# A change to a kernel

A Trainium2 kernel in raw Bass. Each change is traced through the code before it is run; then its result is given, and at the end why.

## The inputs

The reference program's inputs, by name, type and shape:

~~~text
x: float32 [100000, 128]
src: int32 [50000]
dst: int32 [50000]
L0_gnn_W1l: float32 [128, 128]
L0_gnn_b1l: float32 [128]
L0_gnn_W1r: float32 [128, 128]
L0_gnn_W2l: float32 [128, 128]
L0_gnn_b2l: float32 [128]
L0_gnn_W2r: float32 [128, 128]
L1_gnn_W1l: float32 [128, 256]
L1_gnn_b1: float32 [256]
L1_gnn_W1r: float32 [128, 256]
L1_gnn_W2l: float32 [256, 256]
L1_gnn_b2: float32 [256]
L1_gnn_W2r: float32 [256, 256]
L1_gnn_W3l: float32 [256, 128]
L1_gnn_b3: float32 [128]
L1_gnn_W3r: float32 [256, 128]
~~~

## The kernel

This version passes the check below. Parts that the changes do not touch are left out, as marked.

~~~python
from contextlib import ExitStack
import concourse.bass as bass
from concourse import mybir
ALU = mybir.AluOpType
ACT = mybir.ActivationFunctionType
F32 = mybir.dt.float32
F32R = mybir.dt.float32r
I32 = mybir.dt.int32
P = 128
T = 4
GROUP = P * T
EPS = 1e-5
NOWHERE = 1 << 28
RING = 32
LEAD = 6
PHASES = 6
BEHIND, AHEAD = 12, 5
class Counter:
    def __init__(self, sem, step=1):
        self.sem, self.step, self.base = sem, step, 0
# ... lines 21 to 24 left out
class Program:
    def __init__(self, nc, ctx, n_nodes, n_edges):
        self.nc, self.ctx, self.N, self.E = nc, ctx, n_nodes, n_edges
        self.groups = -(-n_nodes // GROUP)
        self.etiles = -(-n_edges // P)
        self.slots = self.groups * T
        self.names = {}
        self.stage = "all"
    def counter(self, name, step=1):
        if name not in self.names:
            self.names[name] = Counter(self.ctx.enter_context(self.nc.semaphore(name)), step)
        return self.names[name]
    def sb(self, ctx, name, shape, dt=F32):
        return ctx.enter_context(self.nc.sbuf_tensor(f"{name}_{self.stage}", shape, dt))
    def ps(self, ctx, name, shape=(P, 512), dt=F32):
        return ctx.enter_context(self.nc.psum_tensor(f"{name}_{self.stage}", list(shape), dt))
def constants(pr):
    nc = pr.nc
    c = pr.ctx
    pr.ident = pr.sb(c, "ident", [P, P])
    pr.ones = pr.sb(c, "ones", [1, P])
    pr.one_col = pr.sb(c, "one_col", [P, 1])
    pr.two_rows = pr.sb(c, "two_rows", [P, P], F32R)
    s_zero, s_ident, s_ones = pr.counter("ident_zeroed"), pr.counter("ident_ready"), pr.counter("ones_ready")
    with nc.Block() as block:
        @block.gpsimd
        def _(pool):
            pool.memset(pr.ident[:, :], 0.0).then_inc(s_zero.sem, 1)
            pool.memset(pr.ones[:, :], 1.0).then_inc(s_ones.sem, 1)
            pool.wait_ge(s_zero.sem, 1)
            pool.affine_select(out=pr.ident[:, :], in_=pr.ident[:, :], compare_op=ALU.not_equal, fill=1.0,
# ... lines 56 to 62 stand in the diff
    C += -C % 8
    full = E // C
    rest = E - full * C
    rows_full, rest_q = E // P, E % P
    J2 = 2 * pr.groups
    pr.t_src = pr.sb(pr.ctx, "t_src", [P, J2], I32)
    pr.t_out = pr.sb(pr.ctx, "t_out", [P, J2], I32)
    pr.t_dst = pr.sb(pr.ctx, "t_dst", [P, J2])
    pr.t_rec = pr.sb(pr.ctx, "t_rec", [P, J2])
    rec_dram = nc.dram_tensor("rec_scratch", [P * C], F32, kind="Internal").ap()
    assert 2 * pr.groups >= J + 1, "two edge tiles a group, and one to spare"
# ... lines 74 to 79 stand in the diff
        d_prev = pr.sb(c, "d_prev", [P, C], I32)
        d_next = pr.sb(c, "d_next", [P, C], I32)
        pos = pr.sb(c, "pos", [P, C])
        flag = pr.sb(c, "flag", [P, C])
        first = pr.sb(c, "first", [P, C])
        last = pr.sb(c, "last", [P, C])
        key = pr.sb(c, "key", [P, C])
        rows = pr.sb(c, "rows", [1, 4 * P])
        carry = pr.sb(c, "carry", [P, 2])
        r_src = pr.sb(c, "r_src", [P, RB, P], I32)
        r_dst = pr.sb(c, "r_dst", [P, RB, P], I32)
        r_srcf = pr.sb(c, "r_srcf", [P, RB, P])
        r_dstf = pr.sb(c, "r_dstf", [P, RB, P])
        r_rec = pr.sb(c, "r_rec", [P, RB, P])
        r_end = pr.sb(c, "r_end", [P, RB, P])
# ... lines 95 to 100 stand in the diff
        block = c.enter_context(nc.Block())
        @block.gpsimd
        def _(pool):
# ... lines 104 to 132 stand in the diff
            for b in range(RB):
                n = min(P, J - b * P)
# ... lines 135 to 140 stand in the diff
            def step(ins, k):
                ins.then_inc(s_v.sem, 1)
# ... lines 143 to 151 stand in the diff
            step(v.tensor_tensor(key[:, :], flag[:, :], pos[:, :], ALU.mult), 2)
            step(v.tensor_tensor_scan(first[:, :], key[:, :], key[:, :], 0.0, ALU.max, ALU.max), 3)
            step(v.tensor_tensor(flag[:, :], d_here[:, :], d_next[:, :], ALU.is_equal), 4)
            step(v.scalar_tensor_tensor(out=key[:, :], in0=flag[:, :], scalar=float(1 << 20),
                                        in1=pos[:, :], op0=ALU.mult, op1=ALU.add), 5)
            step(v.tensor_tensor_scan(last[:, ::-1], key[:, ::-1], key[:, ::-1], float(1 << 22),
                                      ALU.min, ALU.min), 6)
            v.wait_ge(s_pe.sem, 2)
            step(v.tensor_copy(rows[:, 0:2 * P], pc[0:1, 0:2 * P]), 7)
            step(v.tensor_tensor_scan(rows[:, 2 * P:3 * P], rows[:, 0:P], rows[:, 0:P], 0.0,
                                      ALU.max, ALU.max), 8)
            step(v.tensor_tensor_scan(rows[:, 4 * P - 1:3 * P - 1:-1], rows[:, 2 * P - 1:P - 1:-1],
# ... lines 164 to 166 left out
            step(v.tensor_scalar(rows[:, P:2 * P], rows[:, P:2 * P], float(1 << 22), None, ALU.add), 12)
            step(v.tensor_copy(rows[:, P:2 * P - 1], rows[:, 3 * P + 1:4 * P]), 13)
            v.wait_ge(s_pe.sem, 4)
            step(v.tensor_copy(carry[:, :], pc[:, 2 * P:2 * P + 2]), 14)
            step(v.tensor_scalar(first[:, :], first[:, :], carry[:, 0:1], None, ALU.max), 15)
            step(v.tensor_scalar(last[:, :], last[:, :], carry[:, 1:2], None, ALU.min), 16)
            step(v.scalar_tensor_tensor(out=flag[:, :], in0=last[:, :], scalar=1.0, in1=first[:, :],
                                        op0=ALU.add, op1=ALU.subtract), 17)
            step(v.tensor_scalar(flag[:, :], flag[:, :], 1.0, None, ALU.max), 18)
            step(v.reciprocal(key[:, :], flag[:, :]), K_REC)
            step(v.tensor_copy(r_srcf[:, :, :], r_src[:, :, :]), 20)
            step(v.tensor_copy(r_dstf[:, :, :], r_dst[:, :, :]), 21)
            step(v.memset(r_end[:, :, :], 0.0), 22)
            step(v.tensor_tensor(r_end[:, :, 0:P - 1], r_dst[:, :, 0:P - 1], r_dst[:, :, 1:P],
# ... lines 181 to 186 stand in the diff
                step(v.tensor_copy(table[:, :], pt[bank][:, 0:J2]), 25 + n)
# ... lines 188 to 193 stand in the diff
            pe.wait_ge(s_v.sem, 13)
            for n in range(2):
                pe.matmul(pc[:, 2 * P + n:2 * P + n + 1], rows[:, n * P:(n + 1) * P], pr.ones[:, 0:1],
                          start=True, stop=True).then_inc(s_pe.sem, 1)
            pe.wait_ge(s_v.sem, 24)
            pe.wait_ge(s_rec.sem, 16 * (1 + RB))
            for bank, tile in enumerate((r_srcf, r_dstf, r_rec, r_out)):
                for b in range(RB):
                    n = min(P, J2 - b * P)
                    mm = pe.transpose(pt[bank][:, b * P:b * P + n], tile[0:n, b, :], pr.ident[0:n, 0:n])
            mm.then_inc(s_pe.sem, 1)
K_REC = 19
FIRSTS, EXTRAS = T, 3
WINDOWS = FIRSTS + EXTRAS
PLACES = WINDOWS + 1
def window_tables(pr):
    nc, J, G, S = pr.nc, pr.etiles, pr.groups, pr.slots
    WB = max(n for n in range(1, P + 1) if G % n == 0)
    B = G // WB
    RB = -(-2 * G // P)
# ... lines 214 to 219 left out
    pr.t_win2 = pr.sb(c0, "t_win", [P, G * WINDOWS])
    t_win = pr.t_win2[:, :].rearrange("p (g n) -> p g n", n=WINDOWS)
    pr.t_slot = pr.sb(c0, "t_slot", [1, G * PLACES], I32)
    pr.odd = pr.sb(c0, "odd", [1, 1], I32)
    pr.iota = pr.sb(c0, "iota", [P, P])
    with ExitStack() as c:
# ... lines 226 to 237 left out
        before = pr.sb(c, "w_before", [WB, B, T + 1])
# ... lines 239 to 245 left out
        at = pr.sb(c, "w_at", [WB, B, WINDOWS], I32)
# ... lines 247 to 251 left out
        s_i, s_v, s_pe = pr.counter("win_iota"), pr.counter("win_dve"), pr.counter("win_pe")
        s_d, s_g, s_s = pr.counter("win_dram", 16), pr.counter("win_got", 16), pr.counter("win_slots", 16)
        s_m, s_x = pr.counter("win_slot_mod"), pr.counter("win_banks")
        block = c.enter_context(nc.Block())
# ... lines 256 to 259 left out
        def _(pool):
            pool.iota(pr.iota[:, :], pattern=[[1, P]], base=0, channel_multiplier=0,
                      allow_small_or_imprecise_dtypes=True)
            pool.iota(turn[:, :, :, :], pattern=[[0, B], [1, EXTRAS], [0, T]], base=0, channel_multiplier=0,
                      allow_small_or_imprecise_dtypes=True)
            pool.iota(inner[:, :, :, :], pattern=[[0, B], [0, EXTRAS], [1, T]], base=0, channel_multiplier=0,
                      allow_small_or_imprecise_dtypes=True)
            pool.iota(tile[:, :, :], pattern=[[T * WB, B], [1, T]], base=0, channel_multiplier=T,
                      allow_small_or_imprecise_dtypes=True).then_inc(s_i.sem, 1)
            pool.wait_ge(s_v.sem, LAST)
            pool.wait_ge(s_d.sem, 16)
            for n in range(NW):
                pool.indirect_dma_start(got[:, n, :], None, dst_dram,
                                        bass.IndirectOffsetOnAxis(ap=at[:, n // WINDOWS, n % WINDOWS:n % WINDOWS + 1],
                                                                  axis=0),
                                        bounds_check=RB * P - 1, oob_is_err=False).then_inc(s_g.sem, 16)
        @block.sync
        def _(sp):
            sp.dma_start(dst_dram.rearrange("(b p) q -> p b q", p=P), pr.dst_rows[:, :, :]).then_inc(s_d.sem, 16)
            sp.wait_ge(s_m.sem, 2)
            sp.dma_start(slot_dram.rearrange("(b p) s -> p b s", p=WB), slot[:, :, :]).then_inc(s_s.sem, 16)
            sp.wait_ge(s_s.sem, 16)
            sp.dma_start(pr.t_slot[:, :], slot_dram.rearrange("(a i) s -> a (i s)", a=1)).then_inc(s_s.sem, 16)
            sp.wait_ge(s_s.sem, 32)
        @block.tensor
        def _(pe):
            for b in range(RB):
                n = min(P, J2 - b * P)
                mm = pe.matmul(p_first[0:WB, b * P:b * P + n], pr.dst_rows[0:n, b, 0:1].to_broadcast([n, WB]),
                               pr.ident[0:n, 0:n], start=True, stop=True)
            mm.then_inc(s_pe.sem, 1)
            pe.wait_ge(s_v.sem, LAST)
            pe.matmul(p_bad[0:1, 0:1], bad_sum[:, :], pr.one_col[0:WB, :], start=True, stop=True).then_inc(s_pe.sem, 1)
            pe.wait_ge(s_x.sem, NW)
            for n in range(NW):
                mm = pe.transpose(p_win[n // PER][:, (n % PER) * WB:(n % PER + 1) * WB], got[:, n, :],
                                  pr.ident[0:WB, 0:WB])
            mm.then_inc(s_pe.sem, 1)
        @block.vector
        def _(v):
            steps = []
            def step(ins):
                steps.append(ins)
                ins.then_inc(s_v.sem, 1)
# ... lines 304 to 314 left out
            v.wait_ge(s_pe.sem, 1)
# ... lines 316 to 353 left out
            for n in range(EXTRAS - 1):
                step(v.scalar_tensor_tensor(out=column_of[:, :, 0], in0=column_of[:, :, n + 1], scalar=float(T ** (n + 1)),
                                            in1=column_of[:, :, 0], op0=ALU.mult, op1=ALU.add))
            v.tensor_copy(slot[:, :, WINDOWS], column_of[:, :, 0]).then_inc(s_m.sem, 1)
            v.wait_ge(s_g.sem, 16 * NW)
            for n in range(NW):
                b, w = n // WINDOWS, n % WINDOWS
                v.tensor_scalar(got[:, n, :], got[:, n, :], base[:, b, w:w + 1], None,
                                ALU.subtract).then_inc(s_x.sem, 1)
            v.wait_ge(s_pe.sem, 3)
            v.tensor_copy(pr.odd[:, :], p_bad[0:1, 0:1])
# ... lines 365 to 457 stand in the diff
    if not isinstance(k, int) or k > 0:
        eng.wait_ge(counter.sem, counter.at(k))
class At:
    def __init__(self, off, reg=None):
        self.off, self.reg = off, reg
    def n(self, more=0, times=1):
        at = (self.off + more) * times
        return at if self.reg is None else self.reg * (PHASES * times) + at
    def slot(self, depth):
        return self.off % depth
    def turn(self, depth):
        at = self.off // depth
# ... lines 470 to 474 left out
def phased(pr, eng, step):
# ... lines 476 to 478 left out
    turns = (G - LEAD - PHASES) // PHASES
# ... lines 480 to 490 left out
def narrow_pass(pr, cv):
    nc, G = pr.nc, pr.groups
    kt, fo = cv["w"], P
# ... lines 494 to 502 left out
    C = 2 if split else 1
    with ExitStack() as c:
# ... lines 505 to 516 left out
        if norm:
# ... lines 518 to 523 left out
            shift = pr.sb(c, "m_shift", [P, 2, T])
            eps = pr.sb(c, "m_eps", [P, 1])
            held_v = pr.sb(c, "m_held_v", [P, 1])
        if flat is None:
            turned = [pr.ps(c, f"m_turned{i}") for i in range(2)]
# ... lines 529 to 542 left out
        block = c.enter_context(nc.Block())
# ... lines 544 to 558 left out
        def _(sp):
# ... lines 560 to 595 left out
        def _(pool):
# ... lines 597 to 605 left out
            def mix(g):
# ... lines 607 to 609 left out
                pool.tensor_tensor(total[:, s, :, :], total[:, s, :, :], res_in[:, s, :, :],
                                   ALU.add).then_inc(s_mixed.sem, 1)
            def add_bias(g):
                s = g.slot(2)
                wait(pool, res_here[s], g.turn(2) + 1)
                pool.tensor_tensor(res_in[:, s, :, :], res_in[:, s, :, :],
                                   cv["bias"][:, :].unsqueeze(1).to_broadcast([P, T, P]),
                                   ALU.add).then_inc(s_biased.sem, 1)
# ... lines 618 to 635 left out
        def _(pe):
# ... lines 637 to 655 left out
            def places(g):
                _, at = nc.values_load_multi_w_load_instructions(
# ... lines 658 to 665 left out
            def multiply(g, at, u):
# ... lines 667 to 682 left out
                for t in range(2 * u, 2 * u + 2):
                    to = product[s][:, t * C * fo:(t * C + 1) * fo]
# ... lines 685 to 724 left out
        def _(act):
            def take_numbers(p):
                act.activation(e_idx[:, p.slot(D), :], pr.t_src[:, bass.ds(p.n(0, 2), 2)],
                               ACT.Copy).then_inc(s_index.sem, 1)
# ... lines 729 to 733 left out
            def nodes_full(g):
                s = g.slot(2)
                for k in range(kt):
# ... lines 737 to 739 left out
                    act.activation(t_full[:, s, k, :], turned[(s * kt + k) % 2][:, :], FUNC).then_inc(s_full.sem, 1)
            def to_ring(p):
                wait(act, s_eproduct, p.n(1))
                for a in range(2):
                    at = (p.n(0, 2) + a) % RING
                    ins = act.activation(ring[:, bass.ds(at * (C * fo), fo)], e_product[:, a * fo:(a + 1) * fo],
                                         ACT.Copy, scale=pr.t_rec[:, bass.ds(p.n(0, 2) + a, 1)])
                ins.then_inc(s_ringhi.sem if split else s_ring.sem, 1)
            def low_part(g):
# ... lines 749 to 751 left out
                act.activation(part[:, s, :, :], halves(s)[:, :, 1, :], ACT.Copy).then_inc(s_part.sem, 1)
            def deviation(g):
                wait(act, s_meanvar, g.n(1))
                s = g.slot(2)
                act.activation(std[:, s, :], mean_var[:, s, :, 1], ACT.Sqrt, bias=eps[:, :]).then_inc(s_std.sem, 1)
            def normalise(g):
# ... lines 758 to 760 left out
                for t in range(T - shared):
                    if shared and t == T - shared - 1:
                        wait(act, s_rest, g.n(1))
                    ins = act.activation(rows_out[:, s, t, :], total[:, s, t, :], ACT.Identity,
                                         scale=rstd[:, s, t:t + 1], bias=shift[:, s, t:t + 1])
                ins.then_inc(s_normed.sem, 1)
# ... lines 767 to 799 left out
        def _(v):
# ... lines 801 to 807 left out
            def add_up(g):
# ... lines 809 to 811 left out
                if norm:
                    wait(v, s_normed, g.n(-1))
                    if split:
                        wait(v, s_part, g.n(1))
                        v.tensor_tensor(total[:, s, :, :], high, part[:, s, :, :], ALU.add).then_inc(s_sum.sem, 1)
                    else:
# ... lines 818 to 821 left out
                        v.tensor_tensor(total[:, s, :, :], high, res_in[:, s, :, :], ALU.add).then_inc(s_sum.sem, 1)
                else:
                    wait(v, stored[s], g.turn(2))
                    if split:
                        wait(v, s_part, g.n(1))
                        v.tensor_tensor(rows_out[:, s, :, :], high, part[:, s, :, :], ALU.add).then_inc(s_sum.sem, 1)
                    else:
                        v.tensor_tensor(rows_out[:, s, :, :], high,
                                        cv["bias"][:, :].unsqueeze(1).to_broadcast([P, T, fo]),
                                        ALU.add).then_inc(s_sum.sem, 1)
            def ring_low(p):
                wait(v, s_ringhi, p.n(1))
                for a in range(2):
                    at = ((p.n(0, 2) + a) % RING) * (C * fo)
                    ins = v.scalar_tensor_tensor(out=ring[:, bass.ds(at + fo, fo)],
# ... lines 837 to 841 left out
            def moments(g):
                s = g.slot(2)
                wait(v, s_total, g.n(1))
                for t in range(T):
                    ins = v.bn_stats(stats[:, s, t, :], total[:, s, t, :])
                ins.then_inc(s_stats.sem, 1)
            def aggregate(g):
# ... lines 849 to 851 left out
                for t in range(T):
                    ins = v.bn_aggr(mean_var[:, s, t, :], stats[:, s, t, :])
# ... lines 854 to 863 left out
            def normalise_rest(g):
# ... lines 865 to 867 left out
                for t in range(T - shared, T):
                    ins = v.tensor_scalar(rows_out[:, s, t, :], total[:, s, t, :], mean_var[:, s, t, 0:1],
# ... lines 870 to 941 left out
def wide_pass(pr, cv):
    nc, G = pr.nc, pr.groups
    kt, fo = cv["w"], cv["f_out"]
# ... lines 945 to 949 left out
    with ExitStack() as c:
# ... lines 951 to 961 left out
        turned = [pr.ps(c, f"f_turned{i}") for i in range(2)]
# ... lines 963 to 972 left out
        block = c.enter_context(nc.Block())
# ... lines 974 to 988 left out
        def _(sp):
            def load_rows(g):
                wait(sp, s_turned, g.n(-1, kt))
                sp.dma_start(rows_in[:, g.slot(2), :, :], view(h, g, kt * P)).then_inc(rows_here[g.slot(2)].sem, 16)
            def store(g):
                wait(sp, s_sum, g.n(1, U))
                if is_last(g):
                    wait(sp, stored[1 - g.slot(2)], G // 2)
                sp.dma_start(view(out, g, fo), rows_out[:, g.slot(2), :, :]).then_inc(stored[g.slot(2)].sem, 16)
            def step(g, p):
                if g is None:
                    if p.off < 3:
                        load_rows(p)
                    return
                if g.reg is not None or g.off + 3 < G:
                    load_rows(g.plus(3))
                if has(g, 1):
                    store(g.plus(-1))
            phased(pr, sp, step)
            store(At(G - 1))
            for s in range(2):
                wait(sp, stored[s], G // 2)
        @block.gpsimd
        def _(pool):
            bound = pool.to_reg(pr.N - 1)
            def mark():
                return pool.tensor_tensor(held[:, :], pr.ones[:, 0:1], pr.ones[:, 0:1], ALU.mult)
            def gather(p):
                s = p.slot(D)
                for a in range(2):
                    pool.indirect_dma_start(e_rows[:, s, a, :], None, h,
                                            bass.IndirectOffsetOnAxis(ap=e_idx[:, s, a:a + 1], axis=0),
                                            bounds_check=bound, oob_is_err=False).then_inc(gathered[s].sem, 16)
            def step(g, p):
                if p is not None and (p.reg is not None or p.off + D < G):
                    wait(pool, s_index, p.n(D + 1))
                    wait(pool, s_held, p.n(1))
                    mark().then_inc(s_held.sem, 1)
                    gather(p.plus(D))
            mark().then_inc(s_held.sem, 1)
            for p in range(D):
                wait(pool, s_index, p + 1)
                gather(At(p))
            phased(pr, pool, step)
        @block.tensor
        def _(pe):
# ... lines 1035 to 1063 left out
            def multiply(g, at, u):
# ... lines 1065 to 1084 left out
                if u == 1:
                    wait(pe, s_onehot, g.n(0, 2) + 2)
                    for n in range(FIRSTS, WINDOWS):
                        to = bank[:, bass.ds(at[n + EXTRAS] * fo, fo)]
# ... lines 1089 to 1092 left out
            def project(p):
# ... lines 1094 to 1096 left out
                for a in range(2):
                    to = e_product[:, a * fo:(a + 1) * fo]
# ... lines 1099 to 1122 left out
        def _(act):
# ... lines 1124 to 1138 left out
            def ring_hi(p):
                wait(act, s_eproduct, p.n(1))
                for a in range(2):
                    ins = act.activation(ring[:, bass.ds(place(p, a), fo)], e_product[:, a * fo:(a + 1) * fo],
# ... lines 1143 to 1160 left out
        def _(v):
# ... lines 1162 to 1182 left out
            def add_up(g, u):
# ... lines 1184 to 1188 left out
                frm = product[s][:, u * per * fo:(u + 1) * per * fo].rearrange("p (t f) -> p t f", f=fo)
                v.tensor_tensor(rows_out[:, s, here, :], frm, cv["bias"][:, :].unsqueeze(1).to_broadcast([P, per, fo]),
                                ALU.add).then_inc(s_sum.sem, 1)
            def ring_lo(p):
                wait(v, s_ringhi, p.n(1))
                for a in range(2):
                    ins = v.scalar_tensor_tensor(out=ring[:, bass.ds(place(p, a) + fo, fo)],
# ... lines 1196 to 1239 left out
def dense_pass(pr, cv):
    nc, G = pr.nc, pr.groups
    kt, fo = cv["w"], cv["f_out"]
    U = fo // P
    per = T // U
    h, out, res, relu = cv["h"], cv["out"], cv.get("res"), cv["relu"]
    with ExitStack() as c:
# ... lines 1247 to 1251 left out
        turned = [pr.ps(c, f"turned{i}") for i in range(2)]
        product = [pr.ps(c, f"product{i}") for i in range(4)]
        s_in = [pr.counter(f"rows_in{i}", 16) for i in range(2)]
        s_res = [pr.counter(f"res_in{i}", 16) for i in range(2)]
        s_t, s_hi, s_lo = pr.counter("turned_ready"), pr.counter("hi_ready"), pr.counter("lo_ready")
        s_mm, s_sum, s_out = pr.counter("product_ready"), pr.counter("biased"), pr.counter("rows_ready")
        s_st = [pr.counter(f"stored{i}", 16) for i in range(2)]
        block = c.enter_context(nc.Block())
# ... lines 1260 to 1273 left out
        def _(sp):
            def load(g, s, first):
                if not first:
                    sp.wait_ge(s_t.sem, s_t.at((g - 1) * kt))
                sp.dma_start(rows_in[:, s, :, :], view(h, g, kt * P)).then_inc(s_in[s].sem, 16)
                if res is not None:
                    if not first:
                        sp.wait_ge(s_out.sem, s_out.at((g - 1) * U))
                    sp.dma_start(res_in[:, s, :, :], view(res, g, fo)).then_inc(s_res[s].sem, 16)
            def store(g, s):
                sp.wait_ge(s_out.sem, s_out.at((g + 1) * U))
# ... lines 1285 to 1303 left out
        def _(pe):
            def transposes(g, i, s):
                pe.wait_ge(s_in[s].sem, s_in[s].at(i + 1))
# ... lines 1307 to 1315 left out
            def products(g, i, s):
                pe.wait_ge(s_lo.sem, s_lo.at((g + 1) * kt))
                for u in range(U):
                    n = g * U + u
                    bank = product[(s * U + u) % 4]
                    if not (isinstance(g, int) and g * U + u < 2 * U):
                        pe.wait_ge(s_out.sem, s_out.at(n - 2 * U + 1))
                    for tt in range(per):
                        t = u * per + tt
                        to = bank[:, tt * fo:(tt + 1) * fo]
# ... lines 1326 to 1345 left out
        def _(act):
            def body(g, s, first):
                for k in range(kt):
                    n = g * kt + k
                    act.wait_ge(s_t.sem, s_t.at(n + 1))
                    if not first and k == 0:
                        act.wait_ge(s_mm.sem, s_mm.at((g - 1) * U))
                    act.activation(t_hi[:, s, k, :], turned[(s * kt + k) % 2][:, :],
                                   ACT.Relu if relu else ACT.Copy).then_inc(s_hi.sem, 1)
            each(act, body)
        @block.vector
        def _(v):
            def halves(g, s):
                for k in range(kt):
                    n = g * kt + k
                    v.wait_ge(s_hi.sem, s_hi.at(n + 1))
                    v.scalar_tensor_tensor(out=t_lo[:, s, k, :], in0=turned[(s * kt + k) % 2][:, :],
                                           scalar=0.0, in1=t_hi[:, s, k, :].bitcast(F32),
                                           op0=ALU.max if relu else ALU.add,
                                           op1=ALU.subtract).then_inc(s_lo.sem, 1)
            def sums(g, i, s, first):
                for u in range(U):
# ... lines 1368 to 1371 left out
                    to = rows_out[:, s, u * per:(u + 1) * per, :]
                    frm = product[(s * U + u) % 4][:, :].rearrange("p (t f) -> p t f", f=fo)
                    bias = cv["bias"][:, :].unsqueeze(1).to_broadcast([P, per, fo])
                    if res is None:
                        v.tensor_tensor(to, frm, bias, ALU.add).then_inc(s_out.sem, 1)
                    else:
                        v.tensor_tensor(to, frm, bias, ALU.add).then_inc(s_sum.sem, 1)
                        v.wait_ge(s_sum.sem, s_sum.at(n + 1))
                        v.wait_ge(s_res[s].sem, s_res[s].at(i + 1))
                        v.tensor_tensor(to, to, res_in[:, s, u * per:(u + 1) * per, :],
                                        ALU.add).then_inc(s_out.sem, 1)
# ... lines 1383 to 1404 left out
def edge_pass(pr, cv):
    nc, J = pr.nc, pr.etiles
    kt, fo = cv["w"], cv["f_out"]
    h, out, relu = cv["h"], cv["out"], cv["relu"]
    with ExitStack() as c:
# ... lines 1410 to 1423 left out
        s_v, s_pe, s_held = pr.counter("e_dve"), pr.counter("e_pe"), pr.counter("e_held")
        block = c.enter_context(nc.Block())
        @block.gpsimd
        def _(pool):
            def carrier(n):
                pool.wait_ge(s_held.sem, s_held.at(n))
                pool.tensor_tensor(held[:, :], pr.ones[:, 0:1], pr.ones[:, 0:1], ALU.mult).then_inc(s_held.sem, 1)
            bound = pool.to_reg(pr.N - 1)
            pool.tensor_tensor(held[:, :], pr.ones[:, 0:1], pr.ones[:, 0:1], ALU.mult).then_inc(s_held.sem, 1)
# ... lines 1433 to 1435 left out
            def add():
                pool.indirect_dma_start(out, bass.IndirectOffsetOnAxis(ap=i_out[:, :], axis=0), proj[:, :], None,
                                        bounds_check=bound, oob_is_err=False,
                                        compute_op=ALU.add).then_inc(s_add.sem, 16)
# ... lines 1440 to 1453 left out
        def _(v):
            def tile(j, first):
# ... lines 1456 to 1466 left out
                v.wait_ge(s_pe.sem, s_pe.at(3 * j + 1))
                v.tensor_scalar(same[:, :], p_dst[:, 0:P], dcol[:, :], None, ALU.is_equal).then_inc(s_v.sem, 1)
                v.wait_ge(s_pe.sem, s_pe.at(3 * j + 2))
                v.tensor_copy(sums[:, :, :].rearrange("p k n -> p (k n)"), p_sum[:, 0:kt * P]).then_inc(s_v.sem, 1)
                v.wait_ge(s_pe.sem, s_pe.at(3 * j + 3))
# ... lines 1472 to 1476 left out
        def _(pe):
            with pe.Fori(0, J) as j:
                pe.wait_ge(s_idx.sem, s_idx.at(j + 1))
                pe.matmul(p_dst[:, 0:P], dcol[:, :].to_broadcast([P, P]), pr.ident[:, :], start=True,
                          stop=True).then_inc(s_pe.sem, 1)
                pe.wait_ge(s_v.sem, s_v.at(4 * j + 2))
                for k in range(kt):
                    mm = pe.matmul(p_sum[:, k * P:(k + 1) * P], scaled[:, k * P:(k + 1) * P], same[:, :],
                                   start=True, stop=True)
                mm.then_inc(s_pe.sem, 1)
                pe.wait_ge(s_v.sem, s_v.at(4 * j + 3))
                for k in range(kt):
                    mm = pe.matmul(p_out[:, 0:fo], sums[:, k, :], cv["l32"][:, k, :], start=(k == 0),
                                   stop=(k == kt - 1))
                mm.then_inc(s_pe.sem, 1)
# ... lines 1492 to 1497 left out
def norm_pass(pr, frm, to):
    nc, G = pr.nc, pr.groups
    with ExitStack() as c:
        rows = pr.sb(c, "n_rows", [P, 2, T, P])
        done = pr.sb(c, "n_done", [P, 2, T, P])
# ... lines 1503 to 1507 left out
        s_in = [pr.counter(f"n_in{i}", 16) for i in range(2)]
        s_st = [pr.counter(f"n_st{i}", 16) for i in range(2)]
        s_eps, s_bn, s_mv, s_sd, s_rs, s_y = [pr.counter(x) for x in ("n_eps", "n_bn", "n_mv", "n_sd", "n_rs", "n_y")]
        block = c.enter_context(nc.Block())
# ... lines 1512 to 1522 left out
        def _(sp):
            def load(g, i, s):
                if not (isinstance(i, int) and i == 0):
                    sp.wait_ge(s_y.sem, s_y.at(g - 1))
                sp.dma_start(rows[:, s, :, :], view(frm, g)).then_inc(s_in[s].sem, 16)
            each(sp, load)
        @block.scalar
        def _(act):
            act.wait_ge(s_eps.sem, s_eps.at(1))
            def body(g, i, s):
                act.wait_ge(s_mv.sem, s_mv.at(g + 1))
                act.activation(std[:, s, :, 0], mv[:, s, :, 1], ACT.Sqrt, bias=eps[:, :]).then_inc(s_sd.sem, 1)
                act.wait_ge(s_y.sem, s_y.at(g + 1))
                if isinstance(g, int) and g == G - 1:
                    act.wait_ge(s_st[1 - s].sem, s_st[1 - s].at(G // 2))
                act.dma_start(view(to, g), done[:, s, :, :]).then_inc(s_st[s].sem, 16)
            each(act, body)
            for s in range(2):
                act.wait_ge(s_st[s].sem, s_st[s].at(G // 2))
        @block.vector
        def _(v):
            v.memset(eps[:, :], EPS).then_inc(s_eps.sem, 1)
            def body(g, i, s):
                v.wait_ge(s_in[s].sem, s_in[s].at(i + 1))
                for t in range(T):
                    ins = v.bn_stats(stats[:, s, t, :], rows[:, s, t, :])
                ins.then_inc(s_bn.sem, 1)
                v.wait_ge(s_bn.sem, s_bn.at(g + 1))
                v.memset(rstd[:, s, :, 0], 0.0)
                for t in range(T):
                    ins = v.bn_aggr(mv[:, s, t, :], stats[:, s, t, :])
                ins.then_inc(s_mv.sem, 1)
                v.wait_ge(s_sd.sem, s_sd.at(g + 1))
                v.reciprocal(rstd[:, s, :, 0], std[:, s, :, 0]).then_inc(s_rs.sem, 1)
                v.wait_ge(s_rs.sem, s_rs.at(g + 1))
                if not (isinstance(i, int) and i == 0):
                    v.wait_ge(s_st[s].sem, s_st[s].at(i))
                for t in range(T):
                    ins = v.tensor_scalar(done[:, s, t, :], rows[:, s, t, :], mv[:, s, t, 0:1], rstd[:, s, t, :],
                                          ALU.subtract, ALU.mult)
                ins.then_inc(s_y.sem, 1)
            each(v, body)
# ... lines 1565 to 1570 left out
def build(nc, x, src, dst, a_wl1, a_b1, a_wr1, a_wl2, a_b2, a_wr2, b_wl1, b_b1, b_wr1, b_wl2, b_b2, b_wr2,
          b_wl3, b_b3, b_wr3, out, x_flat):
    N = x.shape[0]
    def scratch(name, width):
        return nc.dram_tensor(name, [N, width], F32, kind="Internal").ap()
    h1, o1, x1 = scratch("h1", 128), scratch("o1", 128), scratch("x1", 128)
    g1, g2, o2 = scratch("g1", 256), scratch("g2", 256), scratch("o2", 128)
    with ExitStack() as ctx:
        pr = Program(nc, ctx, N, src.shape[0])
        convs = [
            dict(name="a1", h=x, out=h1, relu=False, w=1, f_out=128, turned=True, flat=x_flat, split=True, Wl=a_wl1, Wr=a_wr1, b=a_b1),
            dict(name="a2", h=h1, out=o1, relu=True, w=1, f_out=128, turned=True, Wl=a_wl2, Wr=a_wr2, b=a_b2,
                 res=x),
            dict(name="b1", h=x1, out=g1, relu=False, w=1, f_out=256, turned=False, Wl=b_wl1, Wr=b_wr1, b=b_b1),
            dict(name="b2", h=g1, out=g2, relu=True, w=2, f_out=256, turned=False, Wl=b_wl2, Wr=b_wr2, b=b_b2),
            dict(name="b3", h=g2, out=o2, relu=True, w=2, f_out=128, turned=False, biased=True, Wl=b_wl3, Wr=b_wr3, b=b_b3,
# ... lines 1587 to 1595 stand in the diff
            for cv in convs:
                pr.stage = cv["name"]
                one_pass = narrow_pass if cv["f_out"] == P else wide_pass
                one_pass(pr, dict(cv, out={"a2": x1, "b3": out}.get(cv["name"], cv["out"])))
        with nc.Else():
            for cv in convs:
                pr.stage = "general_" + cv["name"]
                dense_pass(pr, cv)
                edge_pass(pr, cv)
                if cv["name"] == "a2":
                    norm_pass(pr, o1, x1)
                if cv["name"] == "b3":
# ... lines 1608 to 1611 left out
def kernel(**inputs):
# ... lines 1613 to 1618 left out
    for name in _INS:
        a = _np.ascontiguousarray(inputs[name])
        arrays[f"in_{name}_dram"] = a
        args.append(nc.dram_tensor(f"in_{name}_dram", a.shape, _mybir.dt.from_np(a.dtype), kind="ExternalInput").ap())
    shape = inputs["x"].shape
    args.append(nc.dram_tensor("out_0_dram", shape, F32, kind="ExternalOutput").ap())
    arrays["in_x_flat_dram"] = _np.ascontiguousarray(_np.asarray(inputs["x"]).T)
    args.append(nc.dram_tensor("in_x_flat_dram", shape[::-1], F32, kind="ExternalInput").ap())
# ... lines 1627 to 1629 left out
~~~

## The check

Each version is built for the chip and then run in the instruction-level simulator with its race detector on. The run must end, and the outputs must be finite and agree with the reference within bounds. A version can fail by a data race, a semaphore race, a deadlock, NaN or inf, wrong values, a read of memory that it has not written, or a refusal by the build. The simulator fills memory that was never written with NaN and refuses most reads of bytes that still belong to an earlier tile.

## Change 1, to the kernel above

~~~diff
--- before.py
+++ after.py
@@ -56,7 +56,109 @@
                                base=0, pattern=[[-1, P]], channel_multiplier=1).then_inc(s_ident.sem, 1)
             pool.wait_ge(s_ident.sem, 1)
             pool.wait_ge(s_ones.sem, 1)
-def edge_tables(pr, src, dst):
+class Weights:
+    def __init__(self, pr, convs):
+        self.pr, self.convs = pr, convs
+        for cv in convs:
+            n = cv["name"]
+            kt, fo = cv["w"], cv["f_out"]
+            cv["l32"] = pr.sb(pr.ctx, f"{n}_l32", [P, kt, fo])
+            cv["r2"] = pr.sb(pr.ctx, f"{n}_r2", [P, kt, 2, fo], F32R)
+            cv["r_hi"], cv["r_lo"] = cv["r2"][:, :, 0, :], cv["r2"][:, :, 1, :]
+            cv["bias"] = pr.sb(pr.ctx, f"{n}_bias", [P, fo])
+            cv["r32"] = pr.sb(pr.ctx, f"{n}_r32", [P, kt, fo])
+            if fo > P:
+                cv["l2"] = pr.sb(pr.ctx, f"{n}_l2", [P, kt, 2, fo], F32R)
+            else:
+                cv["bias_row"] = pr.sb(pr.ctx, f"{n}_bias_row", [P, T, P], F32R)
+    def scratch(self, c):
+        pr, convs = self.pr, self.convs
+        self.raws = pr.sb(c, "w_raw", [P, len(convs), 2, 512])
+        self.brows = pr.sb(c, "b_row", [2, len(convs), 256])
+        self.b_hi = pr.sb(c, "b_hi", [2, P], F32R)
+        self.b_lo = pr.sb(c, "b_lo", [2, P])
+        self.zero = pr.sb(c, "b_zero", [P, T, P])
+        self.some = pr.sb(c, "b_some", [2, P])
+        self.turned = pr.ps(c, "w_turned")
+        self.spread = [pr.ps(c, f"w_spread{i}") for i in range(2)]
+        self.s_in = [pr.counter(f"w_loaded{i}", 16) for i in range(len(convs))]
+        self.s_pe, self.s_out, self.s_mid = pr.counter("w_turned"), pr.counter("w_done"), pr.counter("w_mid")
+        self.s_zero = pr.counter("w_zero")
+    def sides(self, i):
+        cv = self.convs[i]
+        n = cv["w"] * cv["f_out"]
+        if not cv["turned"]:
+            return self.raws[:, i, 0, 0:n], self.raws[:, i, 1, 0:n]
+        return self.turned[:, 2 * i * P:(2 * i + 1) * P], self.turned[:, (2 * i + 1) * P:(2 * i + 2) * P]
+    def spread_bias(self, i):
+        fo = self.convs[i]["f_out"]
+        at = sum(cv["f_out"] for cv in self.convs[0:i])
+        return self.spread[at // 512][:, at % 512:at % 512 + fo]
+    def loads(self, sp):
+        for i, cv in enumerate(self.convs):
+            kt, fo = cv["w"], cv["f_out"]
+            raw, brow = self.raws[:, i, :, :], self.brows[:, i, :]
+            for m, key in enumerate(("Wl", "Wr")):
+                if cv["turned"]:
+                    sp.dma_start(raw[:, m, 0:P], cv[key]).then_inc(self.s_in[i].sem, 16)
+                else:
+                    sp.dma_start(raw[:, m, 0:kt * fo].rearrange("p (k n) -> p k n", k=kt),
+                                 cv[key].rearrange("(k p) n -> p k n", p=P)).then_inc(self.s_in[i].sem, 16)
+            for n in range(2):
+                sp.dma_start(brow[n:n + 1, 0:fo], cv["b"].rearrange("(a n) -> a n", a=1)).then_inc(self.s_in[i].sem, 16)
+    def turns(self, pe):
+        for i, cv in enumerate(self.convs):
+            pe.wait_ge(self.s_in[i].sem, 64)
+            if cv["turned"]:
+                for m in range(2):
+                    pe.transpose(self.sides(i)[m], self.raws[:, i, m, 0:P], self.pr.ident[:, :])
+            pe.matmul(self.spread_bias(i), self.pr.ones[:, :], self.brows[0:1, i, 0:cv["f_out"]], start=True,
+                      stop=True).then_inc(self.s_pe.sem, 1)
+    def copies(self, act):
+        act.wait_ge(self.s_zero.sem, 1)
+        for i, cv in enumerate(self.convs):
+            act.wait_ge(self.s_pe.sem, i + 1)
+            act.wait_ge(self.s_in[i].sem, 64)
+            left, right = [t.rearrange("p (k n) -> p k n", k=cv["w"]) for t in self.sides(i)]
+            act.activation(cv["l32"][:, :, :], left, ACT.Copy)
+            act.activation(cv["r32"][:, :, :], right, ACT.Copy)
+            act.activation(cv["bias"][:, :], self.spread_bias(i), ACT.Copy)
+            if "l2" in cv:
+                act.activation(cv["l2"][:, :, 0, :], left, ACT.Copy)
+            else:
+                act.activation(cv["bias_row"][:, :, :], self.zero[:, :, :], ACT.Copy)
+            act.activation(cv["r2"][:, :, 0, :], right, ACT.Copy).then_inc(self.s_out.sem, 1)
+    def clears(self, v):
+        v.memset(self.some[:, :], 1.0)
+        v.memset(self.zero[:, :, :], 0.0).then_inc(self.s_zero.sem, 1)
+        v.wait_ge(self.s_zero.sem, 1)
+        v.tensor_copy(self.pr.two_rows[:, :], self.zero[:, 0, :]).then_inc(self.s_zero.sem, 1)
+        v.wait_ge(self.s_zero.sem, 2)
+        v.tensor_copy(self.pr.two_rows[0:2, :], self.some[:, :])
+    def low_parts(self, v):
+        done = 0
+        for i, cv in enumerate(self.convs):
+            v.wait_ge(self.s_out.sem, i + 1)
+            v.tensor_tensor(cv["r2"][:, :, 1, :], cv["r32"][:, :, :], cv["r2"][:, :, 0, :].bitcast(F32), ALU.subtract)
+            if "l2" in cv:
+                v.tensor_tensor(cv["l2"][:, :, 1, :], cv["l32"][:, :, :], cv["l2"][:, :, 0, :].bitcast(F32), ALU.subtract)
+                continue
+            brow = self.brows[:, i, 0:P]
+            v.tensor_copy(self.b_hi[:, :], brow).then_inc(self.s_mid.sem, 1)
+            v.wait_ge(self.s_mid.sem, done + 1)
+            v.tensor_tensor(self.b_lo[:, :], brow, self.b_hi[:, :].bitcast(F32), ALU.subtract).then_inc(self.s_mid.sem, 1)
+            v.wait_ge(self.s_mid.sem, done + 2)
+            v.tensor_scalar(self.b_lo[:, :], self.b_lo[:, :], self.pr.ident[0:2, 1:2], None,
+                            ALU.mult).then_inc(self.s_mid.sem, 1)
+            v.wait_ge(self.s_mid.sem, done + 3)
+            for n in range(T):
+                ins = v.scalar_tensor_tensor(out=cv["bias_row"][0:2, n, :], in0=self.b_hi[:, :].bitcast(F32),
+                                             scalar=self.pr.ident[0:2, 0:1], in1=self.b_lo[:, :],
+                                             op0=ALU.mult, op1=ALU.add)
+            ins.then_inc(self.s_mid.sem, 1)
+            v.wait_ge(self.s_mid.sem, done + 4)
+            done += 4
+def edge_tables(pr, src, dst, convs):
     nc, E = pr.nc, pr.E
     J = pr.etiles
     C = -(-E // P)
@@ -74,6 +176,7 @@
     src1, dst1 = src, dst
     RB = -(-2 * pr.groups // P)
     rec_view = rec_dram
+    weights = Weights(pr, convs)
     pr.dst_rows = pr.sb(pr.ctx, "dst_rows", [P, RB, P])
     with ExitStack() as c:
         d_here = pr.sb(c, "d_here", [P, C], I32)
@@ -95,6 +198,7 @@
         r_out = pr.sb(c, "r_out", [P, RB, P])
         pt = [pr.ps(c, f"pt{i}") for i in range(4)]
         pc = pr.ps(c, "pc")
+        weights.scratch(c)
         s_fill, s_load, s_pos = pr.counter("tab_filled"), pr.counter("tab_loaded", 16), pr.counter("tab_pos")
         s_rows = pr.counter("dst_rows_kept")
         s_v, s_pe, s_rec = pr.counter("tab_dve"), pr.counter("tab_pe"), pr.counter("tab_rec", 16)
@@ -104,29 +208,24 @@
             pool.iota(pos[:, :], pattern=[[1, C]], base=0, channel_multiplier=C,
                       allow_small_or_imprecise_dtypes=True).then_inc(s_pos.sem, 1)
         n_loads = []
+        def load(eng, to, frm):
+            eng.dma_start(to, frm).then_inc(s_load.sem, 16)
+            n_loads.append(1)
         @block.sync
         def _(sp):
-            sp.wait_ge(s_fill.sem, 5)
-            def load(to, frm):
-                sp.dma_start(to, frm).then_inc(s_load.sem, 16)
-                n_loads.append(1)
+            sp.wait_ge(s_fill.sem, 3)
             def scan_layout(tile, shift):
                 lo = 1 if shift < 0 else 0
                 if shift < 0:
-                    load(tile[0:1, 1:C], dst1[0:C - 1].rearrange("(a n) -> a n", a=1))
+                    load(sp, tile[0:1, 1:C], dst1[0:C - 1].rearrange("(a n) -> a n", a=1))
                 a, b = lo, full
-                load(tile[a:b, :], dst1[a * C + shift:b * C + shift].rearrange("(p n) -> p n", n=C))
+                load(sp, tile[a:b, :], dst1[a * C + shift:b * C + shift].rearrange("(p n) -> p n", n=C))
                 left = rest - max(shift, 0)
-                load(tile[full:full + 1, 0:left],
+                load(sp, tile[full:full + 1, 0:left],
                      dst1[full * C + shift:full * C + shift + left].rearrange("(a n) -> a n", a=1))
             for tile, shift in ((d_here, 0), (d_prev, -1), (d_next, 1)):
                 scan_layout(tile, shift)
-            for tile, arr in ((r_src, src1), (r_dst, dst1)):
-                for b in range(RB):
-                    n = min(P, rows_full - b * P)
-                    load(tile[0:n, b, :], arr[b * P * P:(b * P + n) * P].rearrange("(p n) -> p n", n=P))
-                b, p = rows_full // P, rows_full % P
-                load(tile[p:p + 1, b, 0:rest_q], arr[rows_full * P:E].rearrange("(a n) -> a n", a=1))
+            weights.loads(sp)
             sp.wait_ge(s_v.sem, K_REC)
             sp.dma_start(rec_view.rearrange("(p n) -> p n", n=C), key[:, :]).then_inc(s_rec.sem, 16)
             sp.wait_ge(s_rec.sem, 16)
@@ -135,6 +234,16 @@
                 sp.dma_start(r_rec[0:n, b, :],
                              rec_view[b * P * P:(b * P + n) * P].rearrange("(p n) -> p n", n=P)
                              ).then_inc(s_rec.sem, 16)
+        @block.scalar
+        def _(act):
+            act.wait_ge(s_fill.sem, 5)
+            for tile, arr in ((r_src, src1), (r_dst, dst1)):
+                for b in range(RB):
+                    n = min(P, rows_full - b * P)
+                    load(act, tile[0:n, b, :], arr[b * P * P:(b * P + n) * P].rearrange("(p n) -> p n", n=P))
+                b, p = rows_full // P, rows_full % P
+                load(act, tile[p:p + 1, b, 0:rest_q], arr[rows_full * P:E].rearrange("(a n) -> a n", a=1))
+            weights.copies(act)
         N_LOADS = len(n_loads)
         @block.vector
         def _(v):
@@ -143,9 +252,10 @@
                 v.wait_ge(s_v.sem, k)
             for tile in (d_here, d_prev, d_next):
                 v.memset(tile[:, :], -1).then_inc(s_fill.sem, 1)
-            v.memset(r_rec[:, :, :], 0.0)
             v.memset(r_src[:, :, :], 0).then_inc(s_fill.sem, 1)
             v.memset(r_dst[:, :, :], NOWHERE).then_inc(s_fill.sem, 1)
+            v.memset(r_rec[:, :, :], 0.0)
+            weights.clears(v)
             v.wait_ge(s_load.sem, 16 * N_LOADS)
             v.wait_ge(s_pos.sem, 1)
             step(v.tensor_tensor(flag[:, :], d_here[:, :], d_prev[:, :], ALU.not_equal), 1)
@@ -181,6 +291,7 @@
                                  ALU.is_equal), 23)
             step(v.scalar_tensor_tensor(out=r_out[:, :, :], in0=r_end[:, :, :], scalar=float(NOWHERE),
                                         in1=r_dstf[:, :, :], op0=ALU.mult, op1=ALU.add), 24)
+            weights.low_parts(v)
             v.wait_ge(s_rec.sem, 16 * (1 + RB))
             v.wait_ge(s_pe.sem, 5)
             for n, (table, bank) in enumerate(((pr.t_src, 0), (pr.t_dst, 1), (pr.t_rec, 2), (pr.t_out, 3))):
@@ -188,6 +299,7 @@
             v.tensor_copy(pr.dst_rows[:, :, :], r_dstf[:, :, :]).then_inc(s_rows.sem, 1)
         @block.tensor
         def _(pe):
+            weights.turns(pe)
             pe.wait_ge(s_v.sem, 6)
             pe.matmul(pc[0:1, 0:P], first[:, C - 1:C], pr.ident[:, :], start=True, stop=True).then_inc(s_pe.sem, 1)
             pe.matmul(pc[0:1, P:2 * P], last[:, 0:1], pr.ident[:, :], start=True, stop=True).then_inc(s_pe.sem, 1)
@@ -365,93 +477,6 @@
             for n in range(NW):
                 v.tensor_copy(t_win[:, (n // WINDOWS) * WB:(n // WINDOWS + 1) * WB, n % WINDOWS],
                               p_win[n // PER][:, (n % PER) * WB:(n % PER + 1) * WB])
-def weights(pr, convs):
-    nc = pr.nc
-    for cv in convs:
-        n = cv["name"]
-        kt, fo = cv["w"], cv["f_out"]
-        cv["l32"] = pr.sb(pr.ctx, f"{n}_l32", [P, kt, fo])
-        cv["l2"] = pr.sb(pr.ctx, f"{n}_l2", [P, kt, 2, fo], F32R)
-        cv["r2"] = pr.sb(pr.ctx, f"{n}_r2", [P, kt, 2, fo], F32R)
-        cv["r_hi"], cv["r_lo"] = cv["r2"][:, :, 0, :], cv["r2"][:, :, 1, :]
-        cv["bias"] = pr.sb(pr.ctx, f"{n}_bias", [P, fo])
-        cv["r32"] = pr.sb(pr.ctx, f"{n}_r32", [P, kt, fo])
-        cv["bias_row"] = pr.sb(pr.ctx, f"{n}_bias_row", [P, T, P], F32R)
-    with ExitStack() as c:
-        raws = pr.sb(c, "w_raw", [P, len(convs), 2, 512])
-        brows = pr.sb(c, "b_row", [2, len(convs), 256])
-        b_hi = pr.sb(c, "b_hi", [2, P], F32R)
-        b_lo = pr.sb(c, "b_lo", [2, P])
-        zero = pr.sb(c, "b_zero", [P, T, P])
-        r32 = pr.sb(c, "w_r32", [P, 2, 512])
-        pw = [pr.ps(c, f"pw{i}") for i in range(2)]
-        pbias = pr.ps(c, "pbias")
-        s_in = [pr.counter(f"w_loaded{i}", 16) for i in range(len(convs))]
-        s_pe, s_out, s_mid = pr.counter("w_turned"), pr.counter("w_done"), pr.counter("w_mid")
-        block = c.enter_context(nc.Block())
-        @block.sync
-        def _(sp):
-            for i, cv in enumerate(convs):
-                kt, fo = cv["w"], cv["f_out"]
-                raw, brow = raws[:, i, :, :], brows[:, i, :]
-                for m, key in enumerate(("Wl", "Wr")):
-                    to = raw[:, m, 0:kt * fo].rearrange("p (k n) -> p k n", k=kt)
-                    if cv["turned"]:
-                        sp.dma_start(raw[:, m, 0:P], cv[key]).then_inc(s_in[i].sem, 16)
-                    else:
-                        sp.dma_start(to, cv[key].rearrange("(k p) n -> p k n", p=P)).then_inc(s_in[i].sem, 16)
-                for n in range(2):
-                    sp.dma_start(brow[n:n + 1, 0:fo], cv["b"].rearrange("(a n) -> a n", a=1)).then_inc(s_in[i].sem, 16)
-        @block.tensor
-        def _(pe):
-            for i, cv in enumerate(convs):
-                pe.wait_ge(s_in[i].sem, 64)
-                raw, brow = raws[:, i, :, :], brows[:, i, :]
-                if i:
-                    pe.wait_ge(s_out.sem, 2 * i)
-                if cv["turned"]:
-                    for m in range(2):
-                        pe.transpose(pw[m][:, 0:P], raw[:, m, 0:P], pr.ident[:, :])
-                pe.matmul(pbias[:, 0:cv["f_out"]], pr.ones[:, :], brow[0:1, 0:cv["f_out"]], start=True,
-                          stop=True).then_inc(s_pe.sem, 1)
-        @block.vector
-        def _(v):
-            v.memset(zero[:, :, :], 0.0)
-            v.memset(r32[:, :, :], 1.0).then_inc(s_mid.sem, 1)
-            v.wait_ge(s_mid.sem, 1)
-            v.tensor_copy(pr.two_rows[:, :], zero[:, 0, :]).then_inc(s_mid.sem, 1)
-            v.wait_ge(s_mid.sem, 2)
-            v.tensor_copy(pr.two_rows[0:2, :], r32[0:2, 0, 0:P]).then_inc(s_mid.sem, 1)
-            v.wait_ge(s_mid.sem, 3)
-            for i, cv in enumerate(convs):
-                n = cv["w"] * cv["f_out"]
-                v.wait_ge(s_pe.sem, i + 1)
-                v.wait_ge(s_in[i].sem, 64)
-                raw, brow = raws[:, i, :, :], brows[:, i, :]
-                left, right = (pw[0][:, 0:n], pw[1][:, 0:n]) if cv["turned"] else (raw[:, 0, 0:n], raw[:, 1, 0:n])
-                kt, fo = cv["w"], cv["f_out"]
-                cut = lambda t: t.rearrange("p (k n) -> p k n", k=kt)
-                v.tensor_copy(cv["l32"][:, :, :], cut(left))
-                v.tensor_copy(cv["bias"][:, :], pbias[:, 0:fo])
-                v.tensor_copy(r32[:, 0, 0:n], left)
-                v.tensor_copy(r32[:, 1, 0:n], right)
-                v.tensor_copy(cv["l2"][:, :, 0, :], cut(left))
-                v.tensor_copy(cv["r2"][:, :, 0, :], cut(right))
-                v.tensor_copy(b_hi[:, :], brow[:, 0:P])
-                v.tensor_copy(cv["r32"][:, :, :], cut(right))
-                v.tensor_copy(cv["bias_row"][:, :, :], zero[:, :, :]).then_inc(s_mid.sem, 1)
-                v.wait_ge(s_mid.sem, 2 * i + 4)
-                for m, w2 in enumerate((cv["l2"], cv["r2"])):
-                    v.tensor_tensor(w2[:, :, 1, :], cut(r32[:, m, 0:n]), w2[:, :, 0, :].bitcast(F32), ALU.subtract)
-                v.tensor_tensor(b_lo[:, :], brow[:, 0:P], b_hi[:, :].bitcast(F32), ALU.subtract).then_inc(s_mid.sem, 1)
-                v.wait_ge(s_mid.sem, 2 * i + 5)
-                v.tensor_scalar(b_lo[:, :], b_lo[:, :], pr.ident[0:2, 1:2], None, ALU.mult).then_inc(s_out.sem, 1)
-                v.wait_ge(s_out.sem, 2 * i + 1)
-                for n in range(T):
-                    ins = v.scalar_tensor_tensor(out=cv["bias_row"][0:2, n, :], in0=b_hi[:, :].bitcast(F32),
-                                                 scalar=pr.ident[0:2, 0:1], in1=b_lo[:, :],
-                                                 op0=ALU.mult, op1=ALU.add)
-                ins.then_inc(s_out.sem, 1)
 def node_base(pr, g):
     return pr.N - GROUP if isinstance(g, int) and g == pr.groups - 1 else g * GROUP
 def wait(eng, counter, k):
@@ -1587,9 +1612,8 @@
                  res=x1),
         ]
         constants(pr)
-        edge_tables(pr, src, dst)
+        edge_tables(pr, src, dst, convs)
         window_tables(pr)
-        weights(pr, convs)
         odd = nc.values_load(pr.odd[0:1, 0:1], min_val=0, max_val=1 << 20,
                              skip_runtime_bounds_check_because="a count of node tiles")
         with nc.If(odd == 0):
~~~

### Trace

1. Hunks, in order.
   - `Weights` replaces `weights(pr, convs)`: it keeps `l32`, `r2`, `r32` and `bias`. It makes `l2` only for `f_out` 256 and `bias_row` only for 128. It has scratch `w_raw`, `b_row`, `b_hi`, `b_lo`, `b_zero`, `b_some`, PSUM `w_turned`, `w_spread0` and `w_spread1`, and semaphores `w_loaded*`, `w_turned`, `w_done`, `w_mid`, `w_zero`.
   - `edge_tables` gets `convs`, builds `Weights`, and calls `weights.scratch(c)` after `pt` and `pc`.
   - sync: the wait falls from `s_fill` 5 to 3, and `weights.loads(sp)` is added.
   - scalar: a new stream takes the `r_src`/`r_dst` loads, then `weights.copies`.
   - vector: the `r_rec` memset moves, and `clears` and `low_parts` are added.
   - tensor: `weights.turns(pe)` comes first.
   - The old `weights` block and its call go.

2. PSUM space. `pt` takes 4 banks, `pc` 1, `w_turned` 1 and `w_spread` 2, so 8 of 8. `sides` gives convolution 0 columns 0–255 and convolution 1 columns 256–511 of `w_turned`. `spread_bias` offsets are 0, 128, 256, 512, 768. Thus a1, a2 and b1 fill `spread[0]`, and b2 and b3 take columns 0–255 and 256–383 of `spread[1]`. No output crosses a bank, and the space fits.

3. Loads. Are all `s_load` increments counted? `n_loads` grows in the sync and scalar bodies, and `N_LOADS = len(n_loads)` follows both. Vector waits only for the full `16 * N_LOADS`, so two issuing queues cannot satisfy it early. Weight loads use their own `s_in[i]`: four DMAs of 16, waited as 64. The counts agree.

4. The lowered wait. `sp.wait_ge(s_fill.sem, 3)` covers the memsets of `d_here`, `d_prev` and `d_next`, the first three increments and all from one strict FIFO engine. Scalar waits for 5 before DMA into `r_src` and `r_dst`. The `r_rec` memset now has no `s_fill` increment behind it. The DMA into `r_rec` sits behind `sp.wait_ge(s_v.sem, K_REC)`, and step 19 is a later Vector instruction. That ordering is kept.

5. Deadlock. Scalar issues its loads before `act.wait_ge(self.s_zero.sem, 1)`, and `clears` runs before Vector waits for `s_load`. Tensor's `turns` needs only `s_in`, whose DMAs are issued before sync blocks on `s_v` 19. `low_parts` needs `s_out`, which needs `turns` and `copies`; neither needs a Vector step after 24. Tensor's later waits for `s_v` 24 and `s_rec` come before no producer of `s_out`. No cycle is found.

6. `clears` and `low_parts`. `zero` is ready at `s_zero` 1, the broad `two_rows` copy at 2, and the two-row copy follows. For a1, `s_mid` goes 1, 2, 3, 4 with each read after the matching wait, and `done` becomes 4; a2 uses 5 to 8. b1 and b2 take `continue` without touching `done`, and b3 uses 9 to 12, so its count stays in line. Reuse of `b_hi` follows `done + 4`. `bias_row[0:2]` is written after scalar zeroed it, through `s_out`. The reads of `brows` are ordered through scalar's own `act.wait_ge(self.s_in[i].sem, 64)`. These close.

7. Operands and names. The spread matmul has K=1, M=128 and N at most 256, fp32 into PSUM. Activations read PSUM or SBUF and write SBUF. Whether an unprinted narrow line still reads `l2`, or a wide one `bias_row`, is left out and cannot be decided.

8. The removed waits. The old Tensor loop had `if i: pe.wait_ge(s_out.sem, 2 * i)`, which held convolution i's PSUM writes until Vector had finished with i−1. The new `turns` waits only for `s_in[i]`. Does any byte get overwritten too early? No: every side and bias has its own columns, so no byte is written twice.

9. Are the banks kept apart, though? Run it:
   - i=0: Tensor transposes into `w_turned[0:256]`, writes `spread[0][0:128]`, and `s_pe` becomes 1.
   - Scalar passes `act.wait_ge(self.s_pe.sem, 1)` and reads `w_turned[0:128]`, `w_turned[128:256]`, then `spread[0][0:128]`, and later `w_turned[128:256]` again for `r2`.
   - Tensor for i=1 needs only `s_in[1]` at 64, then writes `w_turned[256:512]` and `spread[0][128:256]`.

   Nothing makes Tensor wait for scalar. Its writes and scalar's reads meet in one 2 KiB bank over all 128 partitions. The Trainium skill's PSUM page says two engines on one bank and quadrant at once raise a collision even at disjoint columns, with wrong data for the reader, and asks for a semaphore by bank rather than by address.

10. Can timing hide it? The DMAs for i=1 are issued directly behind those for i=0 on the same queue. Scalar spends five activations on i=0, four of them PSUM reads; at roughly 186 ns plus 0.83 ns per element, with 128 columns (512 for `bias_row`), that is well above a microsecond. The loads for i=1 can easily land in that span. If scalar were delayed until all of `turns` had run, no overlap would occur, but no line enforces that.

11. More of the same. The write for i=2 to `spread[0][256:512]` can meet scalar's read of `spread[0][128:256]`, and i=4 against i=3 shares `spread[1]`. Vector touches none of these banks. `pc` and `pt` keep their old handshakes: `s_pe` 2 before the copy, `s_v` 13 before the next `pc` writes.

12. Weighing. Loads, counters, deadlock and byte-level ordering all hold. The one fault found is the unordered sharing of `w_turned` and `spread[0]` by Tensor writes and scalar reads, first met between convolutions 0 and 1. It would be reported as a PSUM bank conflict. The doubt is whether a checker that compares only bytes would let it through. The forecast is a data race.

Verdict before the run: it fails with a data race (chance of passing: 37 in 100).

### Result

The version failed with a data race.

~~~text
PsumBankConflict: PSUM bank conflict (core 0): PE WRITE(w_turned_all) and the earlier Activation READ(w_turned_all) both use PSUM bank 5, partitions 0-31, and nothing orders them: the earlier instruction is Activation instruction #15 and engine PE is only synchronized with Activation instructions through #0.
Prior Instruction I-133 : ACT Activation out=[dt.float32r@a1_r2_all_set:[[256, 128], [1, 128]]] in=[dt.float32@w_turned_all_set+128:[[512, 128], [1, 128]], 0, 1, 0] func=ActivationFunctionType.Copy  update:S[w_done]++1
Current Instruction I-291 :  PE Matmult wait:S[w_loaded1]>=64 out=[dt.float32@w_turned_all_set+256:[[512, 128], [1, 128]]] in=[dt.float32@ident_all_set:[[128, 128], [1, 128]], dt.float32@w_raw_all_set+1024:[[5120, 128], [1, 128]]] start_tensor_calc=True stop_tensor_calc=True is_transpose=True tile_size=(128, 128) tile_position=(0, 0) 
~~~

## Trying a fix

Step 9 found this. PE's I-291, the transpose to `w_turned_all_set+256` after `w_loaded1` reached 64, meets Activation #15, I-133, which reads +128 in bank 5, and nothing orders them. The repair must make each convolution's PSUM writes in `turns` wait for the previous convolution's copies, covering both `spread` banks too, or delay scalar until all of `turns` has run.

~~~diff
--- before.py
+++ after.py
@@ -110,4 +110,6 @@
         for i, cv in enumerate(self.convs):
             pe.wait_ge(self.s_in[i].sem, 64)
+            if i:
+                pe.wait_ge(self.s_out.sem, i)
             if cv["turned"]:
                 for m in range(2):
~~~

`w_done` rises once per convolution, on scalar's last activation, so count `i` covers all PSUM reads through convolution i−1. Those copies need only `w_zero`, weight loads and an earlier `w_turned` count, so no cycle forms. Banks, bytes and other counts stay unchanged. The remaining risk is a fault further on that the first report hid, in `low_parts` or in a left-out reader of the weights; the printed handshakes there close. Chance of passing: 89 in 100.

The patched version passed the check.

The run confirms that waiting for `w_done` at `i` removes the conflict, and it reports no second fault; the patched version was not run on a chip. "Those copies need only" leaves out one wait: scalar reaches `copies` behind `act.wait_ge(s_fill.sem, 5)`. Vector's first memsets raise that count before Vector waits for anything, so there is still no cycle. The patch cures the fault, giving up the overlap of Tensor's writes with scalar's copies. "must make each convolution's PSUM writes in `turns` wait" is too wide: i=0 has no predecessor, and i=3 first writes `spread[1]`, while scalar's earlier reads are elsewhere. No other printed place needs mending.

## Why change 1 failed

The deciding rule is from the Trainium skill's PSUM page: two engines must be kept apart by bank and quadrant, even at disjoint columns. Before the change, Tensor was held by `pe.wait_ge(s_out.sem, 2 * i)`, which also kept the shared banks apart. On a chip an overlap raises `PSUM_COLLISION` and gives the reader wrong data; whether the timing overlaps there is not run.

The trace in hindsight. The forecast was right. Step 9 decided it, and step 8 names the removed wait. Recounted: `spread_bias` offsets 0, 128, 256, 512 and 768, `s_mid` up to 12, and, for a1, four PSUM reads in five activations all hold. Step 10 is a timing estimate; the check needs only the missing order. Step 12's doubt about a byte-only checker is settled: this one goes by bank. Step 12 is too narrow where it limits the one fault to `w_turned` and `spread[0]`: `spread[1]` has the same fault, between i=4 and i=3, as step 11 says. Step 7's left-out readers of `l2` and `bias_row` are settled for the build and simulator, since the patched version passed with the same buffers. Step 11's further pairs in `spread[0]` and `spread[1]` are ordered in the patched version by the waits at i=2 and i=4.

To carry over. When a change packs several matmul or transpose outputs into one PSUM bank and drops the writer's wait on its reader, check the order by bank and quadrant rather than by column: each write must be ordered before or after each read of the same bank and quadrant by another engine.
